# A change to a kernel

A Trainium2 kernel in Tile for eight cores. Each change is traced through the code before it is run; then its result is given, and at the end why.

## The inputs

From the reference program:

~~~python
kernel_name = 'mk_recurrent_d1_jaxref_r4_7fe1a6'
~~~

The reference program's inputs, by name, type and shape, before any split over the cores:

~~~text
L0_attn_u: bfloat16 [8, 1024, 256]
L0_attn_in_proj_w: bfloat16 [1156, 256]
L0_attn_conv_w: bfloat16 [640, 4]
L0_attn_conv_b: bfloat16 [640]
L0_attn_dt_bias: bfloat16 [4]
L0_attn_A_log: bfloat16 [4]
L0_attn_D: bfloat16 [4]
L0_attn_rms_w: bfloat16 [512]
L0_attn_out_w: bfloat16 [256, 512]
L0_ffn_gate_w: bfloat16 [16, 256]
L0_ffn_w_gate: bfloat16 [16, 256, 128]
L0_ffn_w_up: bfloat16 [16, 256, 128]
L0_ffn_w_down: bfloat16 [16, 128, 256]
L0_ffn_ws_gate: bfloat16 [256, 128]
L0_ffn_ws_up: bfloat16 [256, 128]
L0_ffn_ws_down: bfloat16 [128, 256]
~~~

## The kernel

This version passes the check below. Parts that the changes do not touch are left out, as marked.

~~~python
# ... lines 1 to 3 stand in the diff
from concourse.libnrt import (
    PhysicalAddress,
    get_dma_mask_from_physical,
    logical_to_physical_core_id,
)
AF = mybir.ActivationFunctionType
OP = mybir.AluOpType
BF = mybir.dt.bfloat16
F32 = mybir.dt.float32
I32 = mybir.dt.int32
U32 = mybir.dt.uint32
AX = mybir.AxisListType
ET = mybir.EngineType
L = 1024
# ... lines 18 to 26 stand in the diff
    nc = tc.nc
    out = outs[0]
    u = ins["L0_attn_u"]
    V, S, G, T = nc.vector, nc.scalar, nc.gpsimd, nc.tensor
    order = mybir.DependencyInfo(mybir.DependencyClass.NoSync, mybir.DependencyReason.DATA)
    def after(inst, dep):
        tc.add_manual_dep(inst.ins, dep.ins.name, order, reason="engine order")
    with (
        tc.tile_pool(name="const", bufs=1) as cp,
        tc.tile_pool(name="work", bufs=2) as wp,
        tc.tile_pool(name="xp", bufs=3) as xp,
        tc.tile_pool(name="rp", bufs=1) as rp,
        tc.tile_pool(name="ps", bufs=6, space=bass.MemoryType.PSUM) as pp,
        tc.tile_pool(name="pst", bufs=2, space=bass.MemoryType.PSUM) as pt,
        tc.manual_schedule(),
    ):
        def mm():
            return pp.tile([128, 512], F32, name="mm")
        def tpb():
            return pt.tile([128, 1024], BF, name="tpb")
        def shared_slot(name, n):
            return rp.tile([128, n], BF, name=name)[:]
        wi = ins["L0_attn_in_proj_w"]
        x = cp.tile([128, 8, H], BF, name="x")
        small = cp.tile([20, H], BF, name="small")
        cw = cp.tile([128, 5, 4], BF, name="cw")
        hv = cp.tile([128, 3, NH], BF, name="hv")
        winp = shared_slot("r4b", 2304).rearrange("p (e h) -> p e h", h=H)
        cbT = cp.tile([128, 5], BF, name="cbT")
# ... lines 56 to 63 stand in the diff
        V.memset(ones[:], 1.0)
        V.memset(zz[:].bitcast(U32), 0)
        for c in range(0, 8, 2):
            (nc.sync, nc.scalar)[c // 2 % 2].dma_start(
# ... lines 68 to 70 left out
        nc.scalar.dma_start(out=cw[:], in_=ins["L0_attn_conv_w"][:, :].rearrange("(e p) k -> p e k", p=128))
        nc.sync.dma_start(out=small[0:16, :], in_=ins["L0_ffn_gate_w"][:, :])
        nc.sync.dma_start(out=small[16:20, :], in_=wi[1152:1156, :])
        nc.sync.dma_start(out=winp[:, 4:9, :], in_=wi[512:1152, :].rearrange("(e p) h -> p e h", p=128))
# ... lines 75 to 87 stand in the diff
        slt = cp.tile([128, 128], BF, name="slt")
        zb = cp.tile([128, 128], BF, name="zb")
        hm = cp.tile([128, 8], F32, name="hm")
# ... lines 91 to 97 stand in the diff
        pj = cp.tile([128, 5, L + 3], BF, name="pj")
        CT0 = cp.tile([128, L], BF, name="CT0")
        BwZ, Ss = [], []
        for i in range(2):
# ... lines 102 to 114 stand in the diff
        sel3 = cp.tile([64, 3, 8], F32, name="sel3")
        for r in (0, 32):
            G.affine_select(out=sel3[r : r + 32], in_=ones[r : r + 32, 0:24].rearrange("p (k a) -> p k a", k=3), pattern=[[-8, 3], [-1, 8]], compare_op=OP.is_equal, fill=0.0, base=0, channel_multiplier=1)
        sel = cp.tile([64, 8], BF, name="sel")
        G.tensor_tensor(out=sel3[:, 0], in0=sel3[:, 0], in1=sel3[:, 1], op=OP.add)
        G.tensor_tensor(out=sel[:], in0=sel3[:, 0], in1=sel3[:, 2], op=OP.add)
        selb = cp.tile([64, 8, 128], BF, name="selb")
        G.tensor_copy(out=selb[:], in_=sel[:, :, None].broadcast_to([64, 8, 128]))
        mA = cp.tile([64, 128], BF, name="mA")
        mB = cp.tile([64, 128], BF, name="mB")
        A2 = cp.tile([64, 128], BF, name="A2")
# ... lines 126 to 131 stand in the diff
        mv = cp.tile([128, 8, 2], F32, name="mv")
        rstd = cp.tile([128, 8], F32, name="rstd")
        nmean = cp.tile([128, 8], F32, name="nmean")
        xT = shared_slot("r4", 2048).rearrange("p (a b) -> p a b", a=2)
        xn = shared_slot("r4c", 2048).rearrange("p (c h) -> p c h", h=H)
        xnT = cp.tile([128, 2, L], BF, name="xnT")
# ... lines 138 to 144 left out
        V.tensor_scalar(out=nmean[:], in0=mv[:, :, 0], scalar1=-1.0, scalar2=None, op0=OP.mult)
        S.activation(rstd[:, 0:1], eps5[:], AF.Sqrt)
        def transpose_tokens(src, dst, q, copy):
            ps = tpb()
            for hh in range(2):
                for c in range(4):
                    T.transpose(ps[:, (hh * 4 + c) * 128 : (hh * 4 + c + 1) * 128], src[:, q * 4 + c, hh::2], ident[:])
            copy(out=dst[:, :, q * 512 : (q + 1) * 512], in_=ps[:].rearrange("p (a b) -> p a b", a=2))
        transpose_tokens(x, xT, 0, S.copy)
        ps = tpb()
# ... lines 155 to 162 stand in the diff
        def weights(e0, ne, copy):
            ps = tpb()
            for hh in range(2):
                for e in range(ne):
                    T.transpose(ps[:, (hh * ne + e) * 128 : (hh * ne + e + 1) * 128], winp[:, e0 + e, hh::2], ident[:])
# ... lines 168 to 177 stand in the diff
        lps = mm()
        for c in range(8):
            for hh in range(2):
                T.matmul(lps[:, c * E : (c + 1) * E], lhsT=xT[:, hh, c * 128 : (c + 1) * 128], rhs=gdT[:, hh, 0:16], start=(hh == 0), stop=(hh == 1))
        lg = cp.tile([128, 8, E], F32, name="lg")
        V.tensor_tensor(out=lg[:], in0=sgps[:, None, 0:16].broadcast_to([128, 8, E]), in1=nmean[:, :, None].broadcast_to([128, 8, E]), op=OP.mult)
        V.tensor_tensor(out=lg[:], in0=lg[:], in1=lps[:, 0:128].rearrange("p (c e) -> p c e", c=8), op=OP.add)
        mx = cp.tile([128, 8, 8], F32, name="mx")
        ix = cp.tile([128, 8, 8], U32, name="ix")
# ... lines 187 to 191 left out
        V.tensor_copy(out=ixf[:], in_=ix[:, :, 0:2])
        oh = cp.tile([128, 2, 8, E], BF, name="oh")
        for k in range(2):
            V.tensor_tensor(out=oh[:, k], in0=ioe[:, None, :].broadcast_to([128, 8, E]), in1=ixf[:, :, k : k + 1].broadcast_to([128, 8, E]), op=OP.is_equal)
        msk = cp.tile([128, 8, E], BF, name="msk")
# ... lines 197 to 202 stand in the diff
                T.matmul(dps[:, c * NH : (c + 1) * NH], lhsT=xnT[:, hh, c * 128 : (c + 1) * 128], rhs=gdT[:, hh, 16:20], start=(hh == 0), stop=(hh == 1))
        dtr = cp.tile([128, 8, NH], F32, name="dtr")
        V.tensor_tensor(out=dtr[:], in0=dps[:, 0:32].rearrange("p (c h) -> p c h", c=8), in1=hv[:, None, 0, :].broadcast_to([128, 8, NH]), op=OP.add)
        sg = cp.tile([128, 8, 2], F32, name="sg")
        V.tensor_tensor(out=sg[:], in0=mx[:, :, 0:2], in1=rstd[:, :, None].broadcast_to([128, 8, 2]), op=OP.mult)
        V.tensor_scalar(out=sg[:], in0=sg[:], scalar1=-87.0, scalar2=None, op0=OP.max)
        def in_proj(e, q, copy):
            ps = mm()
            for hh in range(2):
                T.matmul(ps[:], lhsT=WT[:, hh, 512 + e * 128 : 640 + e * 128], rhs=xnT[:, hh, q * 512 : (q + 1) * 512], start=(hh == 0), stop=(hh == 1))
            copy(out=pj[:, e, 3 + q * 512 : 3 + (q + 1) * 512], in_=ps[:])
# ... lines 214 to 276 stand in the diff
                T.matmul(cps[:, i * 32 : (i + 1) * 32], lhsT=w[:], rhs=dap[:, part], start=(part == 0), stop=(part == 1))
        cum = cps[:, 64:96].rearrange("p (q a) -> p q a", q=4)
        r1 = cp.tile([128, 4, 8], F32, name="r1")
        V.tensor_copy(out=Csp[:, :, :, 0, :], in_=cum[:, :, None, :].broadcast_to([128, 4, 2, 8]))
# ... lines 281 to 286 stand in the diff
        S.activation(dec[:].rearrange("p a c h -> p (a c h)"), cps[:, 0:64], AF.Exp)
        ps = tpb()
        T.transpose(ps[0:32, 512:640], ec16[:], ident[:])
        for q in range(4):
            T.transpose(ps[0:64, q * 128 : (q + 1) * 128], Csp[:, q].rearrange("p d k a -> p (d k a)"), ident[:])
        V.tensor_copy(out=LT[32:64].rearrange("p q i -> p (q i)"), in_=ps[32:64, 0:512])
        segT = cp.tile([32, 512], BF, name="segT")
        V.tensor_copy(out=segT[:], in_=ps[0:32, 0:512])
        def seg_mask(q):
            V.tensor_tensor(out=rhsL[0:32, q % 2], in0=selb[0:32], in1=segT[:, None, q * 128 : (q + 1) * 128].broadcast_to([32, 8, 128]), op=OP.mult)
        seg_mask(0)
        seg_mask(1)
        ecT = cp.tile([32, 128], BF, name="ecT")
        S.copy(out=ecT[:], in_=ps[0:32, 512:640])
        ecd = nc.dram_tensor("ecd", [32, 128], BF)
# ... lines 302 to 317 stand in the diff
            in_proj(e, 1, V.tensor_copy)
        for c in range(8):
            ps = mm()
            T.matmul(ps[:], lhsT=LT[:, c // 2, :], rhs=rhsL[:, c // 2 % 2, (c % 2) * 4 : (c % 2) * 4 + 4, :].rearrange("p a i -> p (a i)"), start=True, stop=True)
            S.activation(Lm[:, c].rearrange("p h i -> p (h i)"), ps[:], AF.Exp)
            if c in (1, 3):
                seg_mask(c // 2 + 2)
        for e in range(2, 4):
            in_proj(e, 1, V.tensor_copy)
        weights(0, 4, V.tensor_copy)
        V.tensor_scalar(out=sg[:], in0=sg[:], scalar1=1.0, scalar2=None, op0=OP.add)
        V.reciprocal(out=sg[:], in_=sg[:])
        ssum = cp.tile([128, 8], F32, name="ssum")
        V.tensor_tensor(out=ssum[:], in0=sg[:, :, 0], in1=sg[:, :, 1], op=OP.add)
        V.tensor_scalar(out=ssum[:], in0=ssum[:], scalar1=1e-20, scalar2=None, op0=OP.add)
        V.reciprocal(out=ssum[:], in_=ssum[:])
        rw = cp.tile([128, 8, 2], F32, name="rw")
        V.tensor_tensor(out=rw[:], in0=sg[:], in1=ssum[:, :, None].broadcast_to([128, 8, 2]), op=OP.mult)
        V.tensor_scalar(out=rw[:], in0=rw[:], scalar1=2.5, scalar2=None, op0=OP.mult)
        xc = cp.tile([128, 5, L], BF, name="xc")
        ash = cp.tile([128, L], BF, name="ash")
        def conv(e, q):
            ps = mm()
            for k in range(4):
                T.matmul(ps[:], lhsT=dg[:, e * 4 + k, :], rhs=pj[:, e, q * 512 + k : q * 512 + k + 512], start=(k == 0), stop=(k == 3))
            S.activation(xc[:, e, q * 512 : (q + 1) * 512], ps[:], AF.Silu, bias=cbT[:, e : e + 1])
        def zproj(h, q):
            sl = slice(q * 512, (q + 1) * 512)
            ps = mm()
            for hh in range(2):
                T.matmul(ps[:], lhsT=WT[:, hh, h * 128 : (h + 1) * 128], rhs=xnT[:, hh, sl], start=(hh == 0), stop=(hh == 1))
            S.activation(zy[0][:, h, sl], ps[:], AF.Tanh, scale=0.5)
        def shared(q):
            sl = slice(q * 512, (q + 1) * 512)
            gu = (mm(), mm())
            for w in range(2):
                for hh in range(2):
                    T.matmul(gu[w][:], lhsT=W[:, E, w, hh * 128 : (hh + 1) * 128], rhs=xnT[:, hh, sl], start=(hh == 0), stop=(hh == 1))
            a = wp.tile([128, 512], BF, name="a")
            S.activation(a[:], gu[0][:], AF.Silu)
            V.tensor_tensor(out=ash[:, sl], in0=a[:], in1=gu[1][:], op=OP.mult)
# ... lines 359 to 379 stand in the diff
                    T.matmul(sp[:, h * 128 : (h + 1) * 128], lhsT=BwZ[c % 2][:, h, :], rhs=XB[:, c, h, :], start=True, stop=True)
                if c == 0:
                    V.tensor_copy(out=Ss[c][:].rearrange("p a b -> p (a b)"), in_=sp[:])
# ... lines 383 to 392 stand in the diff
                o = yp[:, h * 128 : (h + 1) * 128]
                T.matmul(o, lhsT=XB[:, c, h, :], rhs=Lm[:, c, h, :], start=True, stop=(c == 0))
                if c > 0:
                    T.matmul(o, lhsT=Ss[c - 1][:, h, :], rhs=ecb[:, c, h, :], start=False, stop=True)
            yg = wp.tile([128, NH, 128], BF, name="yg")
            V.scalar_tensor_tensor(out=yg[:], in0=zy[0][:, :, c * 128 : (c + 1) * 128], scalar=1.0, in1=yp[:].rearrange("p (h i) -> p h i", h=NH), op0=OP.add, op1=OP.mult)
            y2 = wp.tile([128, NH, 128], BF, name="y2")
            S.activation(y2[:].rearrange("p h i -> p (h i)"), yp[:], AF.Square)
            return yg, y2
        def output_s(c, yg, y2):
            so = mm()
            for h in range(NH):
                T.matmul(so[:, H : H + 1], lhsT=y2[:, h, :], rhs=ones[:, 0:1], start=(h == 0), stop=(h == 3))
            for h in range(NH):
                T.matmul(so[:, 0:H], lhsT=yg[:, h, :], rhs=owT[:, h, :], start=(h == 0), stop=(h == 3))
            V.tensor_scalar(out=rr[:, c : c + 1], in0=so[:, H : H + 1], scalar1=4.0 / 512, scalar2=4e-5, op0=OP.mult, op1=OP.add)
# ... lines 409 to 509 stand in the diff
            T.matmul(f[:, 0:H], lhsT=dw[:, 2 * c, :], rhs=ye[:, c, 0, :], start=False, stop=False)
            T.matmul(f[:, 0:H], lhsT=dw[:, 2 * c + 1, :], rhs=ye[:, c, 1, :], start=False, stop=True)
            gg = wp.tile([128, H], BF, name="gg")
# ... lines 513 to 563 stand in the diff
~~~

## The check

Each version is built for the chip and then run in the instruction-level simulator with its race detector on. The run must end, and the outputs must be finite and agree with the reference within bounds. A version can fail by a data race, a semaphore race, a deadlock, NaN or inf, wrong values, a read of memory that it has not written, or a refusal by the build. The simulator fills memory that was never written with NaN and refuses most reads of bytes that still belong to an earlier tile. Tile gives a tile its slot at its first write; tiles of one tag take their slots in the order in which the code first writes them, while other ready work may be reordered; a deadlock over slots is found when the kernel is built.

## Change 1, to the kernel above

~~~diff
--- before.py
+++ after.py
@@ -1,3 +1,4 @@
+from contextlib import ExitStack
 import concourse.bass as bass
 import concourse.tile as tile
 from concourse import mybir
@@ -18,9 +19,9 @@
 H = 256
 NH = 4
 E = 16
-NB = 31
+NS = 2048
 NV = 15
-PIECES = [(0, 2), (2, 4), (4, 6), (6, 7), (7, 8)]
+PIECES = [(0, 2), (2, 4), (4, 5), (5, 6), (6, 7), (7, 8)]
 def input_shard_spec():
     return {"L0_attn_u": (("core_a", "core_b", "hbm"), None, None)}
 def kernel(tc, ins, outs):
@@ -56,8 +57,8 @@
         ow = cp.tile([128, 2, 512], BF, name="ow")
         rmsw = cp.tile([128, 4], BF, name="rmsw")
         W = cp.tile([128, E + 1, 3, 256], BF, name="W")
-        xs = nc.dram_tensor("xs", [NB * 128, H], BF)
-        eo = nc.dram_tensor("eo", [NB * 128, H], BF)
+        xs = [nc.dram_tensor(f"xs{i}", [NS, H], BF) for i in range(2)]
+        eo = [nc.dram_tensor(f"eo{i}", [NS, H], BF) for i in range(2)]
         Lm = cp.tile([128, 8, NH, 128], BF, name="Lm")
         zz = cp.tile([128, H], BF, name="zz")
         ones = cp.tile([128, 128], BF, name="ones")
@@ -75,13 +76,15 @@
         for i, nm in enumerate(("dt_bias", "A_log")):
             nc.sync.dma_start(out=hv[:, i, :], in_=ins["L0_attn_" + nm][:].partition_broadcast(128))
         nc.sync.dma_start(out=winp[:, 0:4, :], in_=wi[0:512, :].rearrange("(e p) h -> p e h", p=128))
-        for a, n in ((0, 16), (16, 15)):
-            nc.sync.dma_start(out=xs[a * 128 : (a + n) * 128, :].rearrange("(p b) h -> p b h", p=128), in_=zz[:, None, :].broadcast_to([128, n, H]))
+        for i in range(2):
+            nc.sync.dma_start(out=xs[i][:, :].rearrange("(p b) h -> p b h", p=128), in_=zz[:, None, :].broadcast_to([128, 16, H]))
         nc.sync.dma_start(out=hv[:, 2, :], in_=ins["L0_attn_D"][:].partition_broadcast(128))
         nc.sync.dma_start(out=cbT[:], in_=ins["L0_attn_conv_b"][:].rearrange("(e p) -> p e", p=128))
         for i, sh in enumerate(("gate", "up")):
             nc.sync.dma_start(out=W[:, E, i], in_=ins["L0_ffn_ws_" + sh][:, :].rearrange("(p k) m -> p (k m)", k=2))
             nc.sync.dma_start(out=W[:, 0:E, i], in_=ins["L0_ffn_w_" + sh][:].rearrange("e (p k) m -> p e (k m)", k=2))
+        nc.sync.dma_start(out=W[:, E, 2], in_=ins["L0_ffn_ws_down"][:, :])
+        nc.sync.dma_start(out=W[:, 0:E, 2], in_=ins["L0_ffn_w_down"][:].rearrange("e p h -> p e h"))
         ident = cp.tile([128, 128], BF, name="ident")
         tri = cp.tile([128, 128], BF, name="tri")
         ustr = cp.tile([128, 128], BF, name="ustr")
@@ -91,7 +94,9 @@
         eps5 = cp.tile([128, 1], F32, name="eps5")
         V.memset(eps5[:], 1e-5)
         V.memset(zb[:], 0.0)
-        one16 = cp.tile([128, E], F32, name="one16")
+        one16 = cp.tile([128, 2, E], F32, name="one16")
+        V.memset(one16[:], 1.0)
+        V.memset(one16[:, 1, 0:1], 0.0)
         LT = cp.tile([128, 4, 128], BF, name="LT")
         rhsL = cp.tile([128, 2, 8, 128], BF, name="rhsL")
         Csp = cp.tile([128, 4, 2, 4, 8], BF, name="Csp")
@@ -102,13 +107,22 @@
             BwZ.append(cp.tile([128, NH, 128], BF, name=f"BwZ{i}"))
         for i in range(7):
             Ss.append(cp.tile([128, NH, 128], BF, name=f"S{i}"))
+        V.memset(Csp[:], 0.0)
+        V.memset(LT[0:32], 1.0)
+        V.memset(pj[:, :, 0:3], 0.0)
+        V.memset(hm[:], -0.5)
+        amz = [cp.tile([128, 1024], BF, name=f"am{i}") for i in range(2)]
+        for i in range(2):
+            V.memset(amz[i][:].bitcast(U32), 0)
+        for i in range(2):
+            V.memset(BwZ[i][:, :, 0:64], 0.0)
         ioe = cp.tile([128, E], F32, name="ioe")
         off1 = cp.tile([128, E], F32, name="off1")
         iob = cp.tile([1, NV], F32, name="iob")
         G.affine_select(out=ident[:], in_=ones[:], pattern=[[-1, 128]], compare_op=OP.is_equal, fill=0.0, base=0, channel_multiplier=1)
         G.affine_select(out=slt[:], in_=ones[:], pattern=[[1, 128]], compare_op=OP.is_gt, fill=0.0, base=0, channel_multiplier=-1)
         G.iota(ioe[:], pattern=[[1, E]], base=0, channel_multiplier=0, allow_small_or_imprecise_dtypes=True)
-        G.iota(off1[:], pattern=[[128, E]], base=0, channel_multiplier=0, allow_small_or_imprecise_dtypes=True)
+        G.iota(off1[:], pattern=[[64, E]], base=0, channel_multiplier=0, allow_small_or_imprecise_dtypes=True)
         G.affine_select(out=tri[:], in_=ones[:], pattern=[[1, 128]], compare_op=OP.is_ge, fill=0.0, base=0, channel_multiplier=-1)
         G.affine_select(out=ustr[:], in_=ones[:], pattern=[[-1, 128]], compare_op=OP.is_gt, fill=0.0, base=0, channel_multiplier=1)
         G.iota(iob[:], pattern=[[1, NV]], base=0, channel_multiplier=0, allow_small_or_imprecise_dtypes=True)
@@ -126,6 +140,11 @@
         G.affine_select(out=A2[:], in_=ones[0:64, :], pattern=[[1, 128]], compare_op=OP.is_ge, fill=0.0, base=0, channel_multiplier=-2)
         G.affine_select(out=mA[:], in_=A2[:], pattern=[[-1, 128]], compare_op=OP.is_ge, fill=0.0, base=1, channel_multiplier=2)
         G.affine_select(out=mB[:], in_=zb[0:64, :], pattern=[[1, 128]], compare_op=OP.is_ge, fill=-32768.0, base=0, channel_multiplier=-2)
+        G.tensor_copy(out=LT[64:128], in_=mA[:, None, :].broadcast_to([64, 4, 128]))
+        def seg_const(i):
+            G.tensor_scalar(out=rhsL[32:64, i], in0=selb[32:64], scalar1=-1.0, scalar2=None, op0=OP.mult)
+            G.tensor_copy(out=rhsL[64:128, i], in_=mB[:, None, :].broadcast_to([64, 8, 128]))
+        seg_const(0)
         dg = cp.tile([128, 20, 128], BF, name="dg")
         DI = cp.tile([128, NH, 128], BF, name="DI")
         st = cp.tile([128, 8, 6], F32, name="st")
@@ -155,8 +174,8 @@
         for hh in range(2):
             T.transpose(ps[:, hh * 20 : hh * 20 + 20], small[:, hh::2], ident[0:20, 0:20])
         S.copy(out=gdT[:], in_=ps[:, 0:40].rearrange("p (a b) -> p a b", a=2))
+        S.activation(rstd[:], mv[:, :, 1], AF.Sqrt, bias=eps5[:])
         transpose_tokens(x, xT, 1, S.copy)
-        S.activation(rstd[:], mv[:, :, 1], AF.Sqrt, bias=eps5[:])
         V.reciprocal(out=rstd[:], in_=rstd[:])
         for c in (0, 4, 1, 5, 2, 6, 3, 7):
             (V if c < 4 else G).tensor_scalar(out=xn[:, c, :], in0=x[:, c, :], scalar1=nmean[:, c : c + 1], scalar2=rstd[:, c : c + 1], op0=OP.add, op1=OP.mult)
@@ -168,10 +187,8 @@
             copy(out=WT[:, :, e0 * 128 : (e0 + ne) * 128], in_=ps[:, 0 : 256 * ne].rearrange("p (a b) -> p a b", a=2))
         G.affine_select(out=dg[:], in_=cw[:].rearrange("p e k -> p (e k)")[:, :, None].broadcast_to([128, 20, 128]), pattern=[[0, 20], [-1, 128]], compare_op=OP.is_equal, fill=0.0, base=0, channel_multiplier=1)
         G.affine_select(out=DI[:], in_=hv[:, 2, :, None].broadcast_to([128, NH, 128]), pattern=[[0, NH], [-1, 128]], compare_op=OP.is_equal, fill=0.0, base=0, channel_multiplier=1)
-        V.memset(one16[:], 1.0)
-        V.memset(hm[:], -0.5)
+        seg_const(1)
         weights(7, 2, S.copy)
-        weights(4, 3, S.copy)
         sgps = mm()
         for hh in range(2):
             T.matmul(sgps[:, 0:16], lhsT=ones[:], rhs=gdT[:, hh, 0:16], start=(hh == 0), stop=(hh == 1))
@@ -197,6 +214,7 @@
         V.tensor_tensor(out=msk[:], in0=oh[:, 0], in1=oh[:, 1], op=OP.add)
         transpose_tokens(xn, xnT, 0, S.copy)
         transpose_tokens(xn, xnT, 1, S.copy)
+        weights(4, 3, S.copy)
         dps = mm()
         for c in range(8):
             for hh in range(2):
@@ -214,63 +232,56 @@
         rps = mm()
         nps = mm()
         def rank_matmuls():
-            for c in range(8):
-                T.matmul(nps[:, 0:E], lhsT=ones[:], rhs=msk[:, c, :], start=(c == 0), stop=(c == 7))
+            for q in range(2):
+                for c in range(4):
+                    T.matmul(nps[:, q * E : (q + 1) * E], lhsT=ones[:], rhs=msk[:, q * 4 + c, :], start=(c == 0), stop=(c == 3))
             T.matmul(rps[:, 0:128], lhsT=slt[:], rhs=msk[:].rearrange("p c e -> p (c e)"), start=True, stop=False, skip_group_check=True)
-            for c in range(7):
-                T.matmul(rps[:, (c + 1) * E : 128].rearrange("p (c e) -> p c e", e=E), lhsT=ones[:], rhs=msk[:, c : c + 1, :].broadcast_to([128, 7 - c, E]), start=False, stop=(c == 6), skip_group_check=True)
+            for c in range(3):
+                for q in range(2):
+                    T.matmul(rps[:, (q * 4 + c + 1) * E : (q * 4 + 4) * E].rearrange("p (c e) -> p c e", e=E), lhsT=ones[:], rhs=msk[:, q * 4 + c, None, :].broadcast_to([128, 3 - c, E]), start=False, stop=(c == 2 and q == 1), skip_group_check=True)
+        rank_matmuls()
         S.activation(dtr[:], dtr[:], AF.Softplus)
+        ea = cp.tile([128, NH], F32, name="ea")
+        S.activation(ea[:], hv[:, 1, :], AF.Exp)
+        S.activation(sg[:], sg[:], AF.Exp, scale=-1.0)
         in_proj(4, 0, S.copy)
-        rank_matmuls()
-        nbi = cp.tile([128, E], I32, name="nbi")
-        V.tensor_scalar(out=nbi[:], in0=nps[:, 0:E], scalar1=127.0, scalar2=None, op0=OP.add)
-        V.tensor_single_scalar(out=nbi[:], in_=nbi[:], scalar=7, op=OP.arith_shift_right)
-        nov = cp.tile([128, E], F32, name="nov")
+        nbi = cp.tile([128, 2, E], I32, name="nbi")
+        V.tensor_scalar(out=nbi[:], in0=nps[:, 0 : 2 * E].rearrange("p (q e) -> p q e", q=2), scalar1=63.0, scalar2=None, op0=OP.add)
+        V.tensor_single_scalar(out=nbi[:], in_=nbi[:], scalar=6, op=OP.arith_shift_right)
+        nov = cp.tile([128, 2, E], F32, name="nov")
         V.tensor_scalar(out=nov[:], in0=nbi[:], scalar1=-1.0, scalar2=0.0, op0=OP.add, op1=OP.max)
         rkp = rps[:, 0:128].rearrange("p (c e) -> p c e", c=8)
         rk = cp.tile([128, 8, E], F32, name="rk")
         ge = cp.tile([128, 8, E], F32, name="ge")
-        incl = cp.tile([128, E], F32, name="incl")
-        V.tensor_tensor_scan(out=incl[:], data0=one16[:], data1=nov[:], initial=0.0, op0=OP.mult, op1=OP.add)
-        V.tensor_scalar(out=ge[:], in0=rkp, scalar1=127.5, scalar2=None, op0=OP.is_ge)
-        offs = cp.tile([128, E], F32, name="offs")
+        incl = cp.tile([128, 2, E], F32, name="incl")
+        V.tensor_tensor_scan(out=incl[:].rearrange("p q e -> p (q e)"), data0=one16[:].rearrange("p q e -> p (q e)"), data1=nov[:].rearrange("p q e -> p (q e)"), initial=0.0, op0=OP.mult, op1=OP.add)
+        V.tensor_scalar(out=ge[:], in0=rkp, scalar1=63.5, scalar2=None, op0=OP.is_ge)
+        offs = cp.tile([128, 2, E], F32, name="offs")
         V.tensor_tensor(out=offs[:], in0=incl[:], in1=nov[:], op=OP.subtract)
         V.tensor_tensor(out=rk[:], in0=rkp, in1=off1[:, None, :].broadcast_to([128, 8, E]), op=OP.add)
-        V.tensor_scalar(out=offs[:], in0=offs[:], scalar1=128.0, scalar2=1920.0, op0=OP.mult, op1=OP.add)
-        V.tensor_tensor(out=offs[:], in0=offs[:], in1=off1[:], op=OP.subtract)
-        V.tensor_tensor(out=ge[:], in0=ge[:], in1=offs[:, None, :].broadcast_to([128, 8, E]), op=OP.mult)
+        V.tensor_scalar(out=offs[:], in0=offs[:], scalar1=64.0, scalar2=1024.0, op0=OP.mult, op1=OP.add)
+        dta = cp.tile([128, 8, NH], F32, name="dta")
+        V.tensor_tensor(out=dta[:], in0=dtr[:], in1=ea[:, None, :].broadcast_to([128, 8, NH]), op=OP.mult)
+        V.tensor_tensor(out=offs[:], in0=offs[:], in1=off1[:, None, :].broadcast_to([128, 2, E]), op=OP.subtract)
+        V.tensor_scalar(out=dta[:], in0=dta[:], scalar1=-1.0, scalar2=-87.0, op0=OP.mult, op1=OP.max)
+        V.tensor_tensor(out=ge[:].rearrange("p (q c) e -> p q c e", q=2), in0=ge[:].rearrange("p (q c) e -> p q c e", q=2), in1=offs[:, :, None, :].broadcast_to([128, 2, 4, E]), op=OP.mult)
+        dap = cp.tile([128, 2, 32], BF, name="dap")
+        V.tensor_copy(out=dap[:, 0], in_=dta[:].rearrange("p c h -> p (c h)"))
         V.tensor_tensor(out=rk[:], in0=rk[:], in1=ge[:], op=OP.add)
+        V.tensor_tensor(out=dap[:, 1], in0=dta[:].rearrange("p c h -> p (c h)"), in1=dap[:, 0], op=OP.subtract)
         rk2 = cp.tile([128, 2, 8, E], F32, name="rk2")
         V.tensor_tensor(out=rk2[:], in0=oh[:], in1=rk[:, None].broadcast_to([128, 2, 8, E]), op=OP.mult)
         posf = cp.tile([128, 2, 8], F32, name="posf")
         V.reduce_sum(out=posf[:], in_=rk2[:], axis=AX.X)
         pos = cp.tile([128, 2, 8], I32, name="pos")
         V.tensor_copy(out=pos[:], in_=posf[:])
-        V.memset(Csp[:], 0.0)
-        V.memset(LT[0:32], 1.0)
-        V.memset(pj[:, :, 0:3], 0.0)
-        V.tensor_copy(out=LT[64:128], in_=mA[:, None, :].broadcast_to([64, 4, 128]))
-        for i in range(2):
-            V.tensor_scalar(out=rhsL[32:64, i], in0=selb[32:64], scalar1=-1.0, scalar2=None, op0=OP.mult)
-            V.tensor_copy(out=rhsL[64:128, i], in_=mB[:, None, :].broadcast_to([64, 8, 128]))
         for c in range(8):
             for k in range(2):
-                i = G.indirect_dma_start(out=xs[:, :], out_offset=bass.IndirectOffsetOnAxis(ap=pos[:, k, c : c + 1], axis=0), in_=xn[:, c, :], in_offset=None)
-                if c + k > 0:
-                    tc.declare_no_dep(i.ins, group="sc", reason="distinct rows")
-                tc.add_to_no_dep_group("sc", i.ins)
+                i = G.indirect_dma_start(out=xs[c // 4][:, :], out_offset=bass.IndirectOffsetOnAxis(ap=pos[:, k, c : c + 1], axis=0), in_=xn[:, c, :], in_offset=None)
+                if c % 4 + k > 0:
+                    tc.declare_no_dep(i.ins, group=f"sc{c // 4}", reason="distinct rows")
+                tc.add_to_no_dep_group(f"sc{c // 4}", i.ins)
         in_proj(4, 1, S.copy)
-        ea = cp.tile([128, NH], F32, name="ea")
-        S.activation(ea[:], hv[:, 1, :], AF.Exp)
-        S.activation(sg[:], sg[:], AF.Exp, scale=-1.0)
-        dta = cp.tile([128, 8, NH], F32, name="dta")
-        V.tensor_tensor(out=dta[:], in0=dtr[:], in1=ea[:, None, :].broadcast_to([128, 8, NH]), op=OP.mult)
-        V.tensor_scalar(out=dta[:], in0=dta[:], scalar1=-1.0, scalar2=-87.0, op0=OP.mult, op1=OP.max)
-        dap = cp.tile([128, 2, 32], BF, name="dap")
-        V.tensor_copy(out=dap[:, 0], in_=dta[:].rearrange("p c h -> p (c h)"))
-        V.tensor_tensor(out=dap[:, 1], in0=dta[:].rearrange("p c h -> p (c h)"), in1=dap[:, 0], op=OP.subtract)
-        for e in range(2):
-            in_proj(e, 0, S.copy)
         cps = mm()
         for i, w in ((2, tri), (0, ustr), (1, ones)):
             for part in range(2):
@@ -281,6 +292,8 @@
         V.tensor_tensor(out=r1[:], in0=cum, in1=Csp[:, :, 0, 0, :], op=OP.subtract)
         V.tensor_copy(out=Csp[:, :, :, 1, :], in_=r1[:, :, None, :].broadcast_to([128, 4, 2, 8]))
         V.tensor_tensor(out=Csp[:, :, :, 2, :], in0=r1[:, :, None, :].broadcast_to([128, 4, 2, 8]), in1=Csp[:, :, :, 1, :], op=OP.subtract)
+        for e in range(2):
+            in_proj(e, 0, S.copy)
         dec = cp.tile([128, 2, 8, NH], F32, name="dec")
         ec16 = cp.tile([128, 32], BF, name="ec16")
         S.activation(ec16[:], cps[:, 64:96], AF.Exp)
@@ -302,16 +315,14 @@
         nc.sync.dma_start(out=ecd[:, :], in_=ecT[:])
         ecb = cp.tile([128, 8, NH, 128], BF, name="ecb")
         nc.sync.dma_start(out=ecb[:].rearrange("p c h i -> p (c h i)"), in_=ecd[:, :].flatten().partition_broadcast(128))
-        nc.sync.dma_start(out=W[:, E, 2], in_=ins["L0_ffn_ws_down"][:, :])
-        nc.sync.dma_start(out=W[:, 0:E, 2], in_=ins["L0_ffn_w_down"][:].rearrange("e p h -> p e h"))
         nc.sync.dma_start(out=rmsw[:], in_=ins["L0_attn_rms_w"][:].rearrange("(c p) -> p c", p=128))
         nc.sync.dma_start(out=ow[:], in_=ins["L0_attn_out_w"][:, :].rearrange("(o p) c -> p o c", p=128))
-        cmp = cp.tile([1, NV, E], F32, name="cmp")
-        V.tensor_tensor(out=cmp[:], in0=incl[0:1, None, :].broadcast_to([1, NV, E]), in1=iob[:, :, None].broadcast_to([1, NV, E]), op=OP.is_le)
-        bxf = cp.tile([1, NV], F32, name="bxf")
+        cmp = cp.tile([1, 2, NV, E], F32, name="cmp")
+        V.tensor_tensor(out=cmp[:], in0=incl[0:1, :, None, :].broadcast_to([1, 2, NV, E]), in1=iob[:, None, :, None].broadcast_to([1, 2, NV, E]), op=OP.is_le)
+        bxf = cp.tile([1, 2, NV], F32, name="bxf")
         V.reduce_sum(out=bxf[:], in_=cmp[:], axis=AX.X)
-        bx = cp.tile([1, NV], I32, name="bx")
-        V.tensor_scalar(out=bx[:], in0=bxf[:], scalar1=768.0, scalar2=None, op0=OP.mult)
+        bx = cp.tile([1, 2, 16], I32, name="bx")
+        V.tensor_scalar(out=bx[:, :, 0:NV], in0=bxf[:], scalar1=768.0, scalar2=None, op0=OP.mult)
         for e in range(2, 4):
             in_proj(e, 0, S.copy)
         for e in range(2):
@@ -359,21 +370,29 @@
         XB = cp.tile([128, 8, 5, 128], BF, name="XB")
         rr = cp.tile([128, 8], F32, name="rr")
         owT = cp.tile([128, 4, H], BF, name="owT")
+        CBs = cp.tile([128, 8, 128], BF, name="CBs")
+        def cb_stage(q):
+            ps = mm()
+            for c in range(4):
+                sl = slice((q * 4 + c) * 128, (q * 4 + c + 1) * 128)
+                T.matmul(ps[:, c * 128 : (c + 1) * 128], lhsT=xc[:, 4, sl], rhs=CT0[:, sl], start=True, stop=True)
+            V.tensor_tensor(out=CBs[:, q * 4 : q * 4 + 4, :], in0=ps[:].rearrange("p (c i) -> p c i", c=4), in1=tri[:, None, :].broadcast_to([128, 4, 128]), op=OP.mult)
+        def mix_m(c, eng):
+            eng.tensor_tensor(out=Lm[:, c], in0=Lm[:, c], in1=CBs[:, c, None, :].broadcast_to([128, NH, 128]), op=OP.mult)
+        def mix(c):
+            sl = slice(c * 128, (c + 1) * 128)
+            G.tensor_tensor(out=Lm[:, c], in0=Lm[:, c], in1=DI[:], op=OP.add)
+            if c > 0:
+                G.tensor_tensor(out=ecb[:, c], in0=ecb[:, c], in1=xc[:, 4, None, sl].broadcast_to([128, NH, 128]), op=OP.mult)
         def state_a(c):
             sl = slice(c * 128, (c + 1) * 128)
             ps = tpb()
             for e in (4, 0, 1, 2, 3):
                 T.transpose(ps[:, e * 128 : (e + 1) * 128], xc[:, e, sl], ident[:])
-            cb = mm()
-            T.matmul(cb[:, 0:128], lhsT=xc[:, 4, sl], rhs=CT0[:, sl], start=True, stop=True)
-            (V.tensor_copy if c < 4 else S.copy)(out=XB[:, c].rearrange("p a b -> p (a b)"), in_=ps[:, 0:640])
+            S.copy(out=XB[:, c].rearrange("p a b -> p (a b)"), in_=ps[:, 0:640])
             if c < 7:
-                (V if c < 2 else G).tensor_tensor(out=BwZ[c % 2][:, :, 64:128], in0=XB[:, c, 4, None, 0:64].broadcast_to([128, NH, 64]), in1=dec[:, 0, c, :, None].broadcast_to([128, NH, 64]), op=OP.mult)
-            CB = wp.tile([128, 128], BF, name="CB")
-            V.tensor_tensor(out=CB[:], in0=cb[:, 0:128], in1=tri[:], op=OP.mult)
-            return CB
-        def state_b(c, CB):
-            sl = slice(c * 128, (c + 1) * 128)
+                V.tensor_tensor(out=BwZ[c % 2][:, :, 64:128], in0=XB[:, c, 4, None, 0:64].broadcast_to([128, NH, 64]), in1=dec[:, 0, c, :, None].broadcast_to([128, NH, 64]), op=OP.mult)
+        def state_b(c):
             if c < 7:
                 sp = mm()
                 for h in range(NH):
@@ -383,10 +402,6 @@
                 else:
                     for h in range(NH):
                         V.scalar_tensor_tensor(out=Ss[c][:, h, :], in0=Ss[c - 1][:, h, :], scalar=dec[:, 1, c, h : h + 1], in1=sp[:, h * 128 : (h + 1) * 128], op0=OP.mult, op1=OP.add)
-            (V if c < 2 else G).tensor_tensor(out=Lm[:, c], in0=Lm[:, c], in1=CB[:, None, :].broadcast_to([128, NH, 128]), op=OP.mult)
-            G.tensor_tensor(out=Lm[:, c], in0=Lm[:, c], in1=DI[:], op=OP.add)
-            if c > 0:
-                G.tensor_tensor(out=ecb[:, c], in0=ecb[:, c], in1=xc[:, 4, None, sl].broadcast_to([128, NH, 128]), op=OP.mult)
         def output_y(c):
             yp = mm()
             for h in range(NH):
@@ -409,101 +424,67 @@
             S.copy(out=s_all[:, c, :], in_=so[:, 0:H])
         def rms(a, b):
             G.tensor_tensor(out=rr[:, a:b], in0=rr[:, a:b], in1=hm[:, a:b], op=OP.pow)
-        _, regs = nc.values_load_multi_w_load_instructions(bx[0:1, 0:NV], engines=[ET.PE], min_val=0, max_val=E * 768, skip_runtime_bounds_check_because="a count over 16 experts")
+        regs = []
+        def load_regs(q):
+            _, r = nc.values_load_multi_w_load_instructions(bx[0:1, q, 0:NV], engines=[ET.PE], min_val=0, max_val=E * 768, skip_runtime_bounds_check_because="a count over 16 experts")
+            regs.append(r)
         Wf = W[:].rearrange("p e w m -> p (e w m)")
         NG = 8
-        xbs, xts, ams = {}, {}, {}
-        def blocks(g):
-            return range(4 * g, min(4 * g + 4, NB))
-        def wsel(b, a, n):
-            if b < E:
-                return Wf[:, b * 768 + a : b * 768 + a + n]
-            return Wf[:, bass.ds(regs[b - E] + a, n)]
+        xbs, xts = {}, {}
+        def wsel(g, j, a, n):
+            b = g % 4 * 8 + j
+            if b < E or b == 31:
+                e = min(b, E - 1)
+                return Wf[:, e * 768 + a : e * 768 + a + n]
+            return Wf[:, bass.ds(regs[g // 4][b - E] + a, n)]
         def ex_load(g):
-            n = len(blocks(g))
             xbs[g] = xp.tile([128, 4, H], BF, name="xb")
-            nc.sync.dma_start(out=xbs[g][:, 0:n, :], in_=xs[g * 512 : g * 512 + n * 128, :].rearrange("(b p) h -> p b h", p=128))
+            r = g % 4 * 512
+            nc.sync.dma_start(out=xbs[g][:], in_=xs[g // 4][r : r + 512, :].rearrange("(b p) h -> p b h", p=128))
         def ex_transpose(g):
-            n = len(blocks(g))
             tp = tpb()
             for hh in range(2):
-                for b in range(n):
+                for b in range(4):
                     T.transpose(tp[:, (hh * 4 + b) * 128 : (hh * 4 + b + 1) * 128], xbs[g][:, b, hh::2], ident[:])
-            xts[g] = wp.tile([128, 2, 4, 128], BF, name="xt")
-            V.tensor_copy(out=xts[g][:, :, 0:n, :], in_=tp[:].rearrange("p (a b i) -> p a b i", a=2, b=4)[:, :, 0:n, :])
+            xts[g] = wp.tile([128, 2, 512], BF, name="xt")
+            V.tensor_copy(out=xts[g][:], in_=tp[:].rearrange("p (a b) -> p a b", a=2))
         def ex_up(g):
-            n = len(blocks(g))
             gu = (mm(), mm())
             for w in range(2):
-                for b in range(n):
+                for j in range(8):
                     for hh in range(2):
-                        T.matmul(gu[w][:, b * 128 : (b + 1) * 128], lhsT=wsel(4 * g + b, w * 256 + hh * 128, 128), rhs=xts[g][:, hh, b, :], start=(hh == 0), stop=(hh == 1))
+                        T.matmul(gu[w][:, j * 64 : (j + 1) * 64], lhsT=wsel(g, j, w * 256 + hh * 128, 128), rhs=xts[g][:, hh, j * 64 : (j + 1) * 64], start=(hh == 0), stop=(hh == 1))
             a = wp.tile([128, 512], BF, name="a")
-            S.activation(a[:, 0 : n * 128], gu[0][:, 0 : n * 128], AF.Silu)
-            ams[g] = wp.tile([128, 512], BF, name="am")
-            V.tensor_tensor(out=ams[g][:, 0 : n * 128], in0=a[:, 0 : n * 128], in1=gu[1][:, 0 : n * 128], op=OP.mult)
-        def ex_down(g):
-            n = len(blocks(g))
+            S.activation(a[:], gu[0][:], AF.Silu)
+            v = amz[g % 2][:].rearrange("p (a r) -> p a r", a=4)
+            o = bass.AP(v.tensor, v.offset, [v.ap[0], [256, 4], [192, 2], [1, 64]])
+            V.tensor_tensor(out=o, in0=a[:].rearrange("p (a b i) -> p a b i", a=4, b=2), in1=gu[1][:].rearrange("p (a b i) -> p a b i", a=4, b=2), op=OP.mult)
+        def ex_down(g, queue=None):
             eob = wp.tile([128, 4, H], BF, name="eob")
-            for b in range(0, n, 2):
-                m = min(2, n - b)
+            for b in range(2):
                 o = mm()
-                for j in range(m):
-                    T.matmul(o[:, j * H : (j + 1) * H], lhsT=ams[g][:, (b + j) * 128 : (b + j + 1) * 128], rhs=wsel(4 * g + b + j, 512, 256), start=True, stop=True)
-                S.copy(out=eob[:, b : b + m, :].rearrange("p a b -> p (a b)"), in_=o[:, 0 : m * H])
-            nc.sync.dma_start(out=eo[g * 512 : g * 512 + n * 128, :].rearrange("(b p) h -> p b h", p=128), in_=eob[:, 0:n, :])
+                for j in range(4):
+                    jj = b * 4 + j
+                    T.matmul(o[:, j // 2 * H : (j // 2 + 1) * H], lhsT=amz[g % 2][:, jj * 128 : (jj + 1) * 128], rhs=wsel(g, jj, 512, 256), start=(j % 2 == 0), stop=(j % 2 == 1))
+                S.copy(out=eob[:, 2 * b : 2 * b + 2, :].rearrange("p a b -> p (a b)"), in_=o[:])
+            r = g % 4 * 512
+            (queue or nc.sync).dma_start(out=eo[g // 4][r : r + 512, :].rearrange("(b p) h -> p b h", p=128), in_=eob[:])
         zt = cp.tile([128, NH, L], BF, name="zt")
         zy = [zt]
-        V.memset(CT0[64:128, :], 0.0)
-        for e in (4, 0, 1, 2, 3):
-            conv(e, 0)
-        nc.sync.dma_start(out=CT0[0:64, 0:512], in_=xc[64:128, 4, 0:512])
-        conv(4, 1)
-        nc.sync.dma_start(out=CT0[0:64, 512:1024], in_=xc[64:128, 4, 512:1024])
-        for g in range(3):
-            ex_load(g)
-        cbs = {}
-        for i in range(2):
-            V.memset(BwZ[i][:, :, 0:64], 0.0)
-        conv(0, 1)
-        conv(1, 1)
-        cbs[0] = state_a(0)
-        conv(2, 1)
-        state_b(0, cbs[0])
-        cbs[1] = state_a(1)
-        conv(3, 1)
-        state_b(1, cbs[1])
-        cbs[2] = state_a(2)
-        ex_transpose(0)
-        ex_up(0)
-        ex_transpose(1)
-        for g in range(NG):
-            if g + 1 < NG:
-                ex_up(g + 1)
-            if g + 3 < NG:
-                ex_load(g + 3)
-            if g + 2 < NG:
-                ex_transpose(g + 2)
-            if g < 6:
-                state_b(g + 2, cbs[g + 2])
-            ex_down(g)
-            if g < 5:
-                cbs[g + 3] = state_a(g + 3)
-        for q in range(2):
-            for h in range(NH):
-                zproj(h, q)
         dw = shared_slot("r4b", 2304)[:, 0:2048].rearrange("p (a i) -> p a i", i=128)
-        G.affine_select(out=dw, in_=rw[:].rearrange("p c k -> p (c k)")[:, :, None].broadcast_to([128, 16, 128]), pattern=[[0, 16], [-1, 128]], compare_op=OP.is_equal, fill=0.0, base=0, channel_multiplier=1)
         s_all = shared_slot("r4c", 2048).rearrange("p (c h) -> p c h", h=H)
-        ps = tpb()
-        for ct in range(4):
-            for o in range(2):
-                T.transpose(ps[:, (ct * 2 + o) * 128 : (ct * 2 + o + 1) * 128], ow[:, o, ct * 128 : (ct + 1) * 128], ident[:])
-        V.tensor_tensor(out=owT[:], in0=ps[:].rearrange("p (a b) -> p a b", a=4), in1=rmsw[:, :, None].broadcast_to([128, 4, H]), op=OP.mult)
         mineall = shared_slot("r4", 2048).rearrange("p (c h) -> p c h", h=H)
+        ye = cp.tile([128, 4096], BF, name="ye")[:].rearrange("p (c k h) -> p c k h", c=8, k=2)
+        everys = [cp.tile([128, 7, (b - a) * H], BF, name=f"every{i}") for i, (a, b) in enumerate(PIECES)]
+        def out_weights():
+            ps = tpb()
+            for ct in range(4):
+                for o in range(2):
+                    T.transpose(ps[:, (ct * 2 + o) * 128 : (ct * 2 + o + 1) * 128], ow[:, o, ct * 128 : (ct + 1) * 128], ident[:])
+            V.tensor_tensor(out=owT[:], in0=ps[:].rearrange("p (a b) -> p a b", a=4), in1=rmsw[:, :, None].broadcast_to([128, 4, H]), op=OP.mult)
         def gather(c):
             for k in range(2):
-                G.indirect_dma_start(out=ye[:, c, k, :], out_offset=None, in_=eo[:, :], in_offset=bass.IndirectOffsetOnAxis(ap=pos[:, k, c : c + 1], axis=0))
+                G.indirect_dma_start(out=ye[:, c, k, :], out_offset=None, in_=eo[c // 4][:, :], in_offset=bass.IndirectOffsetOnAxis(ap=pos[:, k, c : c + 1], axis=0))
         def combine(c):
             f = mm()
             T.matmul(f[:, 0:H], lhsT=ash[:, c * 128 : (c + 1) * 128], rhs=W[:, E, 2, :], start=True, stop=False)
@@ -513,51 +494,111 @@
             S.activation(gg[:], f[:, 0:H], AF.Silu)
             V.scalar_tensor_tensor(out=gg[:], in0=gg[:], scalar=rr[:, c : c + 1], in1=s_all[:, c, :], op0=OP.mult, op1=OP.mult)
             V.tensor_tensor(out=mineall[:, c, :], in0=gg[:], in1=x[:, c, :], op=OP.add)
-        everys = [cp.tile([128, 7, (b - a) * H], BF, name=f"every{i}") for i, (a, b) in enumerate(PIECES)]
-        ye = cp.tile([128, 4096], BF, name="ye")[:].rearrange("p (c k h) -> p c k h", c=8, k=2)
-        with tc.collective(replica_groups=[list(range(8))], shared_outs=[p[:] for p in everys], sems=len(PIECES)) as cc:
-            def send(i):
-                a, b = PIECES[i]
-                every = everys[i]
-                mine = mineall[:, a:b, :]
-                for arm in tc.SwitchCoreId([ET.Pool, ET.SP], n=128):
-                    lg0 = arm.logical
-                    base = lg0 - lg0 % 8
-                    phys = [logical_to_physical_core_id(base + r, arm.node_id_4, trn_type="TRN2") for r in range(8)]
-                    masks = [get_dma_mask_from_physical(phys[r], phys[0]) for r in range(8)]
-                    if lg0 % 8 == 0:
-                        if i == 0:
-                            cc.wait_entry_barrier(synchronizes=[p[:] for p in everys])
-                        cc.wait_inc(cc.sems[i], sum(bin(m).count("1") for m in masks[1:]), acquire=[every[:]])
-                        nc.sync.dma_start(out=out[0, a * 128 : b * 128, :].rearrange("(c p) h -> p c h", p=128), in_=mine)
-                        for c in range(a, b):
-                            nc.sync.dma_start(out=out[1:8, c * 128 : (c + 1) * 128, :].rearrange("r p h -> p r h"), in_=every[:, :, (c - a) * H : (c - a + 1) * H])
-                    else:
-                        pa = PhysicalAddress.from_phys(phys[0])
-                        cc.remote_dma(every[:, lg0 % 8 - 1, :], mine.rearrange("p c h -> p (c h)"), remote_sem=cc.sems[i], pid=pa.pnc, routing_id=pa.rid, dma_engine_mask=masks[lg0 % 8])
-            gather(0)
-            yy = output_y(0)
-            shared(0)
+        def send(i):
+            a, b = PIECES[i]
+            every = everys[i]
+            mine = mineall[:, a:b, :]
+            for arm in tc.SwitchCoreId([ET.Pool, ET.SP], n=128):
+                lg0 = arm.logical
+                base = lg0 - lg0 % 8
+                phys = [logical_to_physical_core_id(base + r, arm.node_id_4, trn_type="TRN2") for r in range(8)]
+                masks = [get_dma_mask_from_physical(phys[r], phys[0]) for r in range(8)]
+                if lg0 % 8 == 0:
+                    if i == 0:
+                        cc.wait_entry_barrier(synchronizes=[p[:] for p in everys])
+                    cc.wait_inc(cc.sems[i], sum(bin(m).count("1") for m in masks[1:]), acquire=[every[:]])
+                    nc.sync.dma_start(out=out[0, a * 128 : b * 128, :].rearrange("(c p) h -> p c h", p=128), in_=mine)
+                    for c in range(a, b):
+                        nc.sync.dma_start(out=out[1:8, c * 128 : (c + 1) * 128, :].rearrange("r p h -> p r h"), in_=every[:, :, (c - a) * H : (c - a + 1) * H])
+                else:
+                    pa = PhysicalAddress.from_phys(phys[0])
+                    cc.remote_dma(every[:, lg0 % 8 - 1, :], mine.rearrange("p c h -> p (c h)"), remote_sem=cc.sems[i], pid=pa.pnc, routing_id=pa.rid, dma_engine_mask=masks[lg0 % 8])
+        V.memset(CT0[64:128, :], 0.0)
+        G.affine_select(out=dw, in_=rw[:].rearrange("p c k -> p (c k)")[:, :, None].broadcast_to([128, 16, 128]), pattern=[[0, 16], [-1, 128]], compare_op=OP.is_equal, fill=0.0, base=0, channel_multiplier=1)
+        ex_load(0)
+        ex_load(1)
+        for q in range(2):
+            conv(4, q)
+            nc.sync.dma_start(out=CT0[0:64, q * 512 : (q + 1) * 512], in_=xc[64:128, 4, q * 512 : (q + 1) * 512])
+        ex_load(2)
+        conv(0, 0)
+        conv(1, 0)
+        ex_transpose(0)
+        conv(2, 0)
+        ex_up(0)
+        conv(3, 0)
+        cb_stage(0)
+        ex_transpose(1)
+        cb_stage(1)
+        state_a(0)
+        load_regs(0)
+        for c in range(8):
+            mix_m(c, G if c < 4 else V)
+            mix(c)
+            if c == 4:
+                break
+        cc = None
+        yy = {}
+        def ys(c):
+            if c < 8:
+                yy[c] = output_y(c)
+            if c > 0:
+                output_s(c - 1, *yy.pop(c - 1))
+        fill = {
+            0: [lambda: conv(0, 1), lambda: conv(1, 1)],
+            1: [lambda: conv(2, 1), lambda: conv(3, 1)],
+            2: [lambda: zproj(0, 0), lambda: zproj(1, 0)],
+            3: [out_weights, lambda: zproj(2, 0), lambda: zproj(3, 0)],
+            4: [lambda: shared(0), lambda: ys(0)],
+            5: [lambda: ys(1), lambda: ys(2)],
+            6: [lambda: ys(3), lambda: zproj(0, 1)],
+            7: [lambda: zproj(1, 1)],
+        }
+        stack = ExitStack()
+        with stack:
+            for g in range(NG):
+                fs = list(fill[g])
+                if g + 1 < NG:
+                    ex_up(g + 1)
+                if g + 3 < NG:
+                    ex_load(g + 3)
+                state_b(g)
+                fs.pop(0)()
+                ex_down(g, nc.scalar if g == 7 else None)
+                if g == 0:
+                    load_regs(1)
+                if g + 2 < NG:
+                    ex_transpose(g + 2)
+                if g < 7:
+                    state_a(g + 1)
+                for f in fs:
+                    f()
+                if g == 3:
+                    cc = stack.enter_context(tc.collective(replica_groups=[list(range(8))], shared_outs=[p[:] for p in everys], sems=len(PIECES)))
+                    for c in range(4):
+                        gather(c)
+                    for c in range(5, 8):
+                        mix_m(c, V)
+                        mix(c)
+                if g == 6:
+                    output_s(3, *yy.pop(3))
+                    rms(0, 4)
+                    combine(0)
+                    combine(1)
+                    combine(2)
+                    combine(3)
+                    send(0)
+                    send(1)
+            for c in range(4, 8):
+                gather(c)
+            zproj(2, 1)
+            zproj(3, 1)
+            yy[4] = output_y(4)
             shared(1)
-            for c in range(1, 8):
-                nxt = output_y(c)
-                output_s(c - 1, *yy)
-                yy = nxt
-                gather(c)
-                if c == 4:
-                    rms(0, 4)
-                if c >= 5:
-                    combine(c - 5)
-                if c == 7:
-                    send(0)
-            output_s(7, *yy)
+            for c in range(5, 8):
+                ys(c)
+            output_s(7, *yy.pop(7))
             rms(4, 8)
-            combine(3)
-            send(1)
-            combine(4)
-            combine(5)
-            send(2)
-            combine(6)
-            send(3)
-            combine(7)
-            send(4)
+            for c in range(4, 8):
+                combine(c)
+                send(c - 2)
~~~

### Trace

1. Hunks in order.
   - ExitStack import. `NB` gives way to `NS = 2048`; `PIECES` goes from five to six.
   - `xs`, `eo` become two DRAM tensors each of 2048 rows; the zero fill covers both. The down weights load earlier.
   - `one16` becomes [128,2,16] with a zero at [1,0]. Memsets move up; new `amz` tiles (2 x 2048 bytes per partition). The `off1` step goes from 128 to 64.
   - Constants for `LT`, `rhsL` move from V to G (`seg_const`).
   - The rstd Sqrt and `weights(4, 3)` move.
   - Ranks, counts, `nbi`, `nov`, `incl`, `offs`, `ge`, `pos` are done per half of the tokens with blocks of 64. The scatter goes to `xs[c // 4]`.
   - `dta`, `dap` and in_proj are reordered. `cmp`, `bxf`, `bx` gain a half axis.
   - `CBs` is added, with `cb_stage`, `mix_m`, `mix`; `state_a` and `state_b` are cut down.
   - The expert stage: `wsel(g, j, ...)`, eight blocks of 64 per group, zero-padded `amz`, paired down matmuls.
   - A new main loop with `fill`; the collective is entered at g == 3; sends are spread out.

2. Row fills: `xs[i][:, :].rearrange("(p b) h -> p b h", p=128)` has b = 16, so 128 x 16 = 2048 rows are all zeroed. Every `ex_load` range, r = 0, 512, 1024, 1536 plus 512, is covered.

3. Does the block count fit? Each half has 512 tokens and two picks each, 1024 entries over 16 experts. The sum of ceil(n/64) is at most (1024 + 16 x 63)/64, floored to 31. One home block per expert leaves at most 15 overflow blocks, which is `NV`. Blocks 16 to 30 use `regs[...][b - E]`, indices 0 to 14, and block 31 falls to expert 15 as a spare.

4. Ranks. `slt` selects p < i, so the rank inside a chunk is zero-based. For q = 0, c = 0 the extra matmul covers columns 16 to 64, chunks 1 to 3; for q = 1, c = 2 columns 112 to 128, chunk 7. Each output is (4-c-1) x 16 wide and matches `broadcast_to([128, 3 - c, E])`. The first matmul covers all 128 columns with start, so the later ones accumulate. In `nps` the q = 1 start clears the bank's bits only after the q = 0 group has ended; by the Trainium skill's PSUM page the data stay.

5. Scan. `one16[:, 1, 0:1]` is zero, so at index 16 the state becomes 0 x state + nov and the second half restarts. `nbi` is (n + 63) >> 6: n = 64 gives 1, nov 0; n = 65 gives 2, nov 1. `ge` flags ranks of 64 and above. All three agree.

6. Row position: is the overflow constant right? The code sets `offs = incl - nov`, the exclusive count X of earlier overflow blocks. Then `scalar1=64.0, scalar2=1024.0`, minus `off1`, times `ge`, added to rank + `off1`. For a rank r of 64 or more the row is r + 64X + 1024. Take the first overflowing expert, X = 0, r = 64: row 1088, which is block 17. The first block after the 16 home blocks is block 16, row 1024. The old text used 1920 = 2048 - 128: it subtracted the home block's 128 ranks that the rank still carries. The matching value here is 1024 - 64 = 960. The new line does not subtract 64.

7. Does the reader shift to match? `cmp` tests `incl[e] <= v`, with v from `iob` starting at 0; the sum is the expert that owns overflow index v. `wsel` uses `regs[g // 4][b - E]`, so block 16 takes v = 0 and block 17 takes v = 1. A token of overflow index v sits in block 17 + v and is multiplied with the expert of v + 1. Example: experts 2 and 5 each hold 70 entries and nothing else overflows. incl is 0,0,1,1,1,2,...; v = 0 gives 2, v = 1 gives 5, v = 2 gives 16. Expert 2's six extra entries lie in block 17 and are run with expert 5. Expert 5's lie in block 18 and are run with offset 16 x 768, the shared expert. Nothing in `ex_load`, `wsel` or `gather` undoes this; `gather` reads the same `pos` and returns the wrong expert's row.

8. Is it exercised? The mean load is 1024/16 = 64 entries per expert per half, exactly the block size. Unless every expert gets exactly 64, some expert exceeds 64 in that half. Drawn inputs make overflow practically certain. With X at most 14 in front of the last block, rows end at block 31, row 2047: in bounds, weights finite. The fault gives finite wrong rows.

9. Expert layout. The output AP has strides 256, 192, 1: j = 0 writes columns 0 to 63, j = 1 writes 192 to 255. Block jj = 1 starts at 128, so its live columns are output partitions 64 to 127. The others were zeroed by `V.memset(amz[i][:].bitcast(U32), 0)`. Pairs j = 0,1 add into one [128, 256] region and j = 2,3 into the next; each pair closes before the other opens. The rows match `"(b p) h -> p b h"`.

10. `amz` reuse: `ex_up(g+1)` writes the slot of (g+1) % 2, last read by `ex_down(g-1)`, issued in the previous trip; Tile tracks that WAR. `xb` has three slots: `ex_load(g+3)` at trip g follows `ex_transpose(g)`. `xt` has two slots; `ex_transpose(g+2)` follows `ex_up(g)`. None of these waits on itself.

11. Order of y: `ys(0)` at g = 4 follows all four `zproj(h, 0)` and `out_weights`; `ys(3)` at g = 6 needs `Ss[2]`, made at g = 2. `output_s(3)` pops what `ys(3)` left. After the loop `output_y(4)` follows `zproj(2, 1)` and `zproj(3, 1)`; `ys(5)` pops 4; the last pop is 7. Each is present.

12. `gather(0..3)` comes after `ex_down(3)`, so all of `eo[0]` is written. `gather(4..7)` follows `ex_down(7)`. Is core 0's SP held by `cc.wait_inc` before it? g = 7 stores on `nc.scalar`, and the other cores send without core 0's SP; no cycle shows. `cc` is the enclosing function's variable, set before `send(0)`.

13. `G.tensor_copy(out=LT[64:128], in_=mA[...])` moves partitions 0 to 63 onto 64 to 127 on GpSimd. The Trainium skill does not say that this is refused. It touches SBUF only, so the ban on PSUM is kept. SBUF growth is about 2 KiB for `amz` net of `am`, plus 2 KiB for `CBs`, less `CB`; the total cannot be formed here.

14. Weighing. The 1024 in `offs` is an off-by-one-block fault on every schedule: overflow entries run through another expert's weights. It is finite and in bounds, orders nothing wrongly, and appears in the comparison. Remaining risks (space, the GpSimd partition move) are only possible. The forecast is wrong values.

Verdict before the run: it gives wrong values (chance of passing: 4 in 100).

### Result

The version was refused by the build.

~~~text
ValueError: Not enough space for pool "rp" with 12.5 kb per partition, max_allocated=0 in MemoryType.SB. There was 9.15625 kb per partition left
Pool allocated at kernel.py:47
~~~

## Trying a fix

Pool "rp" holds r4 and r4c at 2048 and r4b at 2304 bf16 columns: 12800 bytes, the 12.5 kb. Only 9.15625 kb, 9376 bytes, remain, so 3424 are missing. In the change, `amz` adds 4096 bytes, `CBs` 2048, `cmp` 960 and the small tiles about 450; dropping `am` and `CB` returns 2560. The net, about 4992, exceeds the likely 1568 spare before. At least 3424 must be recovered. `rhsL` is also 4096 bytes and dies with the last `Lm` matmul, before `ex_up(0)` writes `amz`. Giving both one slot recovers enough and keeps the padded layout; its zeroing must then follow those matmuls. Step 6's fault also stands behind the refusal: overflow ranks still carry 64, so the offset base must be 1024 - 64 = 960.

~~~diff
--- before.py
+++ after.py
@@ -112,7 +112,4 @@
         V.memset(pj[:, :, 0:3], 0.0)
         V.memset(hm[:], -0.5)
-        amz = [cp.tile([128, 1024], BF, name=f"am{i}") for i in range(2)]
-        for i in range(2):
-            V.memset(amz[i][:].bitcast(U32), 0)
         for i in range(2):
             V.memset(BwZ[i][:, :, 0:64], 0.0)
@@ -260,5 +257,5 @@
         V.tensor_tensor(out=offs[:], in0=incl[:], in1=nov[:], op=OP.subtract)
         V.tensor_tensor(out=rk[:], in0=rkp, in1=off1[:, None, :].broadcast_to([128, 8, E]), op=OP.add)
-        V.tensor_scalar(out=offs[:], in0=offs[:], scalar1=64.0, scalar2=1024.0, op0=OP.mult, op1=OP.add)
+        V.tensor_scalar(out=offs[:], in0=offs[:], scalar1=64.0, scalar2=960.0, op0=OP.mult, op1=OP.add)
         dta = cp.tile([128, 8, NH], F32, name="dta")
         V.tensor_tensor(out=dta[:], in0=dtr[:], in1=ea[:, None, :].broadcast_to([128, 8, NH]), op=OP.mult)
@@ -514,4 +511,7 @@
                     pa = PhysicalAddress.from_phys(phys[0])
                     cc.remote_dma(every[:, lg0 % 8 - 1, :], mine.rearrange("p c h -> p (c h)"), remote_sem=cc.sems[i], pid=pa.pnc, routing_id=pa.rid, dma_engine_mask=masks[lg0 % 8])
+        am2 = cp.tile([128, 2, 8, 128], BF, name="rhsL")
+        V.memset(am2[:], 0.0)
+        amz = [am2[:, i].rearrange("p a i -> p (a i)") for i in range(2)]
         V.memset(CT0[64:128, :], 0.0)
         G.affine_select(out=dw, in_=rw[:].rearrange("p c k -> p (c k)")[:, :, None].broadcast_to([128, 16, 128]), pattern=[[0, 16], [-1, 128]], compare_op=OP.is_equal, fill=0.0, base=0, channel_multiplier=1)
~~~

The shared slot returns 4096 bytes, leaving 13472 for the 12800 of "rp", 672 to spare. The memset waits only for `Lm` matmuls that stand earlier in the code, so no slot cycle arises. With 960 the first overflow rank lands on row 1024, block 16. Open risks are the hand-built output pattern in `ex_up`, two sets of 15 PE registers live together, and the late collective. Chance of passing: 72 in 100.

The patched version passed the check.

The run confirms that one slot for `rhsL` and the padded tile makes the version fit, and that the passing program has 960. It does not show 1024 failing, since no run tested that hunk alone; the patched version was not run on a chip. The patch cures the fault. It gives up the early zeroing in 4-byte words: the memset now waits for the `Lm` matmuls. Giving `CBs` the slot of `selb` would free 2048 bytes, too few alone.

## Why change 1 failed

The space check decides the case: the tiles of every open SBUF pool are reserved side by side, and in these pools, none of which closes before the end, without `offset=`, a tile in a `bufs=1` pool shares bytes with another only when both carry one tag, which by default is the name. Before the change about 1568 spare bytes per partition protected these lines, and the change grew by more than that.

The second rule is that, unless the reader shifts to match, a row offset must subtract the ranks of the home block that the rank still carries, as 1920 = 2048 - 128 did. With blocks of 64 that gives 1024 - 64 = 960.

On a chip. The build refuses this version, so no program exists and nothing reaches a chip.

The trace in hindsight. Step 13 went wrong: "SBUF growth is about 2 KiB for `amz` net of `am`, plus 2 KiB for `CBs`, less `CB`; the total cannot be formed here." It omitted `cmp` and the small tiles, about 1.4 KB, and gave up the sum against the roughly 208 KiB per partition that the Trainium skill's SBUF page gives as usable. Step 14 then ranked space as merely possible, though a build refusal comes before any value.

The block-offset fault of steps 6 to 8 follows from the code, but no run showed it.

Step 12 left it open whether `cc.wait_inc` holds SP. By default it holds no engine; core 0's later reads and writes of `every` wait for the count, here the stores from `every` that SP issues.

To carry over. When a change adds whole-kernel tiles to a kernel whose SBUF is nearly full, add up every tile per partition, sizing undeclared ones from their uses, and compare with the roughly 208 KiB usable before tracing values.
